# A change to a kernel

A Trainium2 kernel in raw Bass. Each change is traced through the code before it is run; then its result is given, and at the end why.

## The inputs

From the reference program:

~~~python
kernel_name = 'mk_decoder_preln_d4_seqx_r8_3a02b1'
~~~

The reference program's inputs, by name, type and shape:

~~~text
x: float32 [16, 64, 128]
ctx_1024: float32 [16, 64, 128]
mask_Bx1x1xS2_ff0: float32 [16, 1, 1, 64]
L0_attn_w_qkv: float32 [384, 128]
L0_attn_w_proj: float32 [128, 128]
L0_attn_b_proj: float32 [128]
L0_attn_q_gamma: float32 [8]
L0_attn_q_beta: float32 [8]
L0_attn_k_gamma: float32 [8]
L0_attn_k_beta: float32 [8]
L0_xattn_wq: float32 [128, 128]
L0_xattn_wk: float32 [128, 128]
L0_xattn_wv: float32 [128, 128]
L0_xattn_fc_w: float32 [128, 128]
L0_xattn_fc_b: float32 [128]
L0_xattn_rel_table: float32 [511, 16]
L0_ffn_router_weight: float32 [64, 128]
L0_ffn_expert_bias: float32 [64]
L0_ffn_w1: float32 [64, 128, 64]
L0_ffn_w2: float32 [64, 64, 128]
L0_ffn_sw1: float32 [256, 128]
L0_ffn_sw2: float32 [128, 256]
L1_attn_w_qkv: float32 [128, 384]
L1_attn_scale: float32 [16, 1, 1]
L1_attn_w_out: float32 [128, 128]
L1_attn_b_out: float32 [128]
L1_xattn_tgt_bias: float32 [1, 1, 64, 64]
L1_xattn_src_wq: float32 [128, 128]
L1_xattn_src_bq: float32 [128]
L1_xattn_src_wk: float32 [128, 128]
L1_xattn_src_bk: float32 [128]
L1_xattn_src_wv: float32 [128, 128]
L1_xattn_src_bv: float32 [128]
L1_xattn_src_wo: float32 [128, 128]
L1_xattn_src_bo: float32 [128]
L1_xattn_tgt_wq: float32 [128, 128]
L1_xattn_tgt_bq: float32 [128]
L1_xattn_tgt_wk: float32 [128, 128]
L1_xattn_tgt_bk: float32 [128]
L1_xattn_tgt_wv: float32 [128, 128]
L1_xattn_tgt_bv: float32 [128]
L1_xattn_tgt_wo: float32 [128, 128]
L1_xattn_tgt_bo: float32 [128]
L1_xattn_lstm_w: float32 [384, 512]
L1_xattn_lstm_b: float32 [512]
L1_xattn_ffn_w1: float32 [128, 512]
L1_xattn_ffn_b1: float32 [512]
L1_xattn_ffn_w2: float32 [512, 128]
L1_xattn_ffn_b2: float32 [128]
L1_ffn_ln1_g: float32 [128]
L1_ffn_ln1_b: float32 [128]
L1_ffn_Wqkv: float32 [128, 384]
L1_ffn_Wproj: float32 [128, 128]
L1_ffn_ln2_g: float32 [128]
L1_ffn_ln2_b: float32 [128]
L1_ffn_Wgate: float32 [128, 8]
L1_ffn_W1: float32 [8, 128, 512]
L1_ffn_b1: float32 [8, 512]
L1_ffn_W2: float32 [8, 512, 128]
L1_ffn_b2: float32 [8, 128]
L2_attn_W: float32 [128, 128]
L2_attn_b: float32 [128]
L2_xattn_w_q: float32 [128, 128]
L2_xattn_w_k: float32 [128, 128]
L2_xattn_w_v: float32 [128, 128]
L2_xattn_w_o: float32 [128, 128]
L2_ffn_gate_w: float32 [128, 16]
L2_ffn_gate_b: float32 [16]
L2_ffn_ew1: float32 [16, 128, 256]
L2_ffn_ew3: float32 [16, 128, 256]
L2_ffn_ew2: float32 [16, 256, 128]
L2_ffn_sw1: float32 [2, 128, 256]
L2_ffn_sw3: float32 [2, 128, 256]
L2_ffn_sw2: float32 [2, 256, 128]
L3_attn_Wq: float32 [128, 1024]
L3_attn_Wk: float32 [128, 1024]
L3_attn_Wv: float32 [128, 1024]
L3_attn_Wb: float32 [128, 8]
L3_attn_Wa: float32 [128, 8]
L3_attn_A_log: float32 [8]
L3_attn_dt_bias: float32 [8]
L3_attn_Wg: float32 [128, 1024]
L3_attn_o_norm_w: float32 [128]
L3_attn_Wo: float32 [1024, 128]
L3_attn_W_fc: float32 [128, 512]
L3_attn_W_proj: float32 [512, 128]
L3_xattn_Wq: float32 [128, 128]
L3_xattn_bq: float32 [128]
L3_xattn_Wk: float32 [128, 128]
L3_xattn_bk: float32 [128]
L3_xattn_Wv: float32 [128, 128]
L3_xattn_bv: float32 [128]
L3_xattn_Wo: float32 [128, 128]
L3_xattn_bo: float32 [128]
L3_ffn_w_gate: float32 [384, 128]
L3_ffn_w_up: float32 [384, 128]
L3_ffn_w_down: float32 [128, 384]
~~~

## The kernel

This version passes the check below. Parts that the changes do not touch are left out, as marked.

~~~python
from contextlib import ExitStack, contextmanager
import numpy as np
import concourse.bass as bass
from concourse import mybir
ALU = mybir.AluOpType
ACT = mybir.ActivationFunctionType
AX = mybir.AxisListType
F32 = mybir.dt.float32
BF16 = mybir.dt.bfloat16
P = 128
SEQ = 64
BATCH = 16
TOK = BATCH * SEQ
TILES = TOK // P
# ... lines 15 to 18 left out
HALF = 512
# ... lines 20 to 50 left out
    at, out = 0, {}
# ... lines 52 to 98 left out
class Chain:
    def __init__(self, eng, sem, base=0):
        self.eng, self.sem, self.base, self.n = eng, sem, base, 0
    def mark(self, ins):
        ins.then_inc(self.sem, 1)
        self.n += 1
    def join(self):
        self.eng.wait_ge(self.sem, self.base + self.n)
    def step(self, ins):
        self.mark(ins)
        self.join()
# ... lines 110 to 125 stand in the diff
        RW = sb("RW", [P, R_COLS])
        CS = sb("CS", [P, C_COLS])
        X = sb("X", [P, TILES, P])
        XN = sb("XN", [P, TILES, P])
        XR = sb("XR", [P, TILES, P])
        HT = sb("HT", [P, TOK])
        CT = sb("CT", [P, TOK])
        QT = sb("QT", [P, TOK])
        KT = sb("KT", [P, TOK])
        VD = sb("VD", [P, BATCH, HEADS, SLOT])
        identb = sb("identb", [P, P], BF16)
        causalb = sb("causalb", [P, SEQ], BF16)
        strictb = sb("strictb", [P, SEQ], BF16)
        upperb = sb("upperb", [P, P], BF16)
        onesb = sb("onesb", [P, P], BF16)
        pickb = sb("pickb", [P, 32 * P], BF16)
# ... lines 142 to 147 stand in the diff
        def w(name):
            a, n = W_AT[name]
            return WT[:, a:a + n]
        def row(name):
# ... lines 152 to 157 left out
        with phase("loaded", "made") as (block, s):
            @block.sync
            def _(sp):
                sp.dma_start(X[:, :, :], d["x"]).then_inc(s["loaded"], 16)
                sp.dma_start(CS[:, :], d["consts"]).then_inc(s["loaded"], 16)
                sp.dma_start(CT[:, :], d["ctxT"]).then_inc(s["loaded"], 16)
                sp.dma_start(SRC[:, :, :], d["src_bias"]).then_inc(s["loaded"], 16)
            @block.scalar
            def _(act):
                act.dma_start(WT[:, :], d["weights"]).then_inc(s["loaded"], 16)
                act.dma_start(RW[:, :], d["rows"][0:1, :].broadcast_to([P, R_COLS])).then_inc(s["loaded"], 16)
                act.wait_ge(s["loaded"], 96)
            @block.vector
            def _(dve):
                dve.wait_ge(s["loaded"], 96)
                for dst, name in ((identb, "ident"), (causalb, "causal"), (strictb, "strict"),
                                  (upperb, "upper"), (onesb, "ones"), (pickb, "pick")):
# ... lines 175 to 181 stand in the diff
                def _(dve):
                    c = Chain(dve, s["stat"])
                    for t in range(TILES):
                        c.mark(dve.bn_stats(stats[:, t, :], src[:, t, :]))
                    c.join()
                    for t in range(TILES):
                        c.mark(dve.bn_aggr(mv[:, t, :], stats[:, t, :]))
                    c.join()
                    if rms:
                        c.step(dve.tensor_tensor(rstd[:, :], mv[:, :, 0], mv[:, :, 0], ALU.mult))
                        c.step(dve.tensor_tensor(mv[:, :, 1], mv[:, :, 1], rstd[:, :], ALU.add))
                        c.step(dve.memset(mv[:, :, 0], 0.0))
                    c.step(dve.tensor_scalar(rstd[:, :], mv[:, :, 1], eps, None, ALU.add))
                    dve.wait_ge(s["rooted"], 1)
                    c.step(dve.reciprocal(rstd[:, :], rstd[:, :]))
                    for t in range(TILES):
                        dve.tensor_scalar(dst[:, t, :], src[:, t, :], mv[:, t, 0:1], rstd[:, t:t + 1],
                                          ALU.subtract, ALU.mult).then_inc(s["normed"], 1)
                @block.tensor
                def _(pe):
                    for t in range(TILES):
                        pe.wait_ge(s["normed"], t + 1)
                        pe.transpose(PS[:, t // 4, (t % 4) * P:(t % 4 + 1) * P], dst[:, t, :], ident)\
# ... lines 205 to 210 stand in the diff
                        act.wait_ge(s["turned"], 4 * h + 4)
                        o = dstT[:, h * HALF:(h + 1) * HALF]
                        if gain is None:
                            act.activation(o, PS[:, h, :], ACT.Copy).then_inc(s["copied"], 1)
                        else:
                            act.activation(o, PS[:, h, :], ACT.Identity, bias=shift, scale=gain)\
                               .then_inc(s["copied"], 1)
                    act.wait_ge(s["copied"], 2)
        def project(items, values=None):
            twice = BIG[3][:, 1024:3072].rearrange("p (b c k) -> p b c k", b=BATCH, c=2)
            with phase("made", "evac", "twice", "vmade", "vevac") as (block, s):
                @block.scalar
                def _(act):
                    if values:
                        act.activation(twice, values[0][:, :].rearrange("p (b k) -> p b k", b=BATCH).unsqueeze(2)
                                       .broadcast_to([P, BATCH, 2, SEQ]), ACT.Copy).then_inc(s["twice"], 1)
                @block.tensor
                def _(pe):
                    for n, (dst, wt, src, bias, factor) in enumerate(items):
                        if n >= 2:
                            pe.wait_ge(s["evac"], n - 1)
                        for h in range(2):
                            pe.matmul(PS[:, 2 * (n % 2) + h, :], wt, src[:, h * HALF:(h + 1) * HALF],
                                      start=True, stop=True).then_inc(s["made"], 1)
                    if values:
                        src, wv, brow = values
                        pe.wait_ge(s["twice"], 1)
                        for b in range(BATCH):
# ... lines 239 to 243 left out
                            mm.then_inc(s["vmade"], 1)
                def evacuate(eng, n):
                    dst, wt, src, bias, factor = items[n]
                    eng.wait_ge(s["made"], 2 * n + 2)
# ... lines 248 to 250 left out
                def _(dve):
# ... lines 252 to 256 left out
                    if values:
                        em = cst("emask").unsqueeze(1).unsqueeze(3).broadcast_to([P, 4, HEADS, HD])
                        for g in range(BATCH // 4):
                            dve.wait_ge(s["vmade"], 4 * g + 4)
# ... lines 261 to 264 left out
        def token_qk(wq, wk, rotate_norm, factor):
# ... lines 266 to 268 left out
            G = 2 * TILES * HEADS
# ... lines 270 to 274 left out
            with phase("made", "copied", "vec", "rooted", "ready", "turned", "evac") as (block, s):
                @block.tensor
                def _(pe):
                    for t in range(TILES):
# ... lines 279 to 281 left out
                        pe.matmul(o[:, P:2 * P], ht, wk, start=True, stop=True).then_inc(s["made"], 1)
                    pe.wait_ge(s["ready"], 1)
                    for n in range(2):
                        for t in range(TILES):
                            pe.transpose(PS[:, 4 + 2 * n + t // 4, (t % 4) * P:(t % 4 + 1) * P],
                                         QK[:, (2 * t + n) * P:(2 * t + n + 1) * P], ident).then_inc(s["turned"], 1)
                @block.scalar
                def _(act):
                    act.wait_ge(s["made"], TILES)
                    act.activation(QK.rearrange("p (a b) -> p a b", a=4), PS[:, 0:4, :], ACT.Copy).then_inc(s["copied"], 1)
                    if rotate_norm:
                        act.wait_ge(s["vec"], 6)
                        act.activation(rs, va, ACT.Sqrt).then_inc(s["rooted"], 1)
                    for n in range(2):
                        act.wait_ge(s["turned"], TILES * (n + 1))
                        dst = (QT, KT)[n]
                        act.activation(dst[:, :].rearrange("p (a b) -> p a b", a=2), PS[:, 4 + 2 * n:6 + 2 * n, :],
                                       ACT.Copy, scale=factor if n == 0 else 1.0).then_inc(s["evac"], 1)
                    act.wait_ge(s["evac"], 2)
                @block.vector
                def _(dve):
                    c = Chain(dve, s["vec"])
                    dve.wait_ge(s["copied"], 1)
                    if rotate_norm:
# ... lines 306 to 311 left out
                        dve.wait_ge(s["rooted"], 1)
# ... lines 313 to 329 left out
                    dve.tensor_tensor(QK, A, B, ALU.add).then_inc(s["ready"], 1)
# ... lines 331 to 414 left out
                        dve.tensor_copy(SB, PS[:, 7, :].rearrange("p (t k) -> p t k", t=TILES)).then_inc(s["spread"], 1)
# ... lines 416 to 436 left out
                        dve.tensor_tensor(dst[:, t, :], dst[:, t, :], PS[:, 7, P:2 * P], ALU.add).then_inc(s["added"], 1)
# ... lines 438 to 478 left out
                def _(pe):
                    for t in range(TILES):
                        pe.transpose(PS[:, t // 4, (t % 4) * P:(t % 4 + 1) * P], src[:, t, :], ident)\
                          .then_inc(s["turned"], 1)
                @block.scalar
                def _(act):
                    for h in range(2):
                        act.wait_ge(s["turned"], 4 * h + 4)
                        act.activation(dstT[:, h * HALF:(h + 1) * HALF], PS[:, h, :], ACT.Copy).then_inc(s["copied"], 1)
                    act.wait_ge(s["copied"], 2)
# ... lines 489 to 529 left out
                def _(act):
                    if kind == "sigmoid":
                        act.wait_ge(s["logits"], TILES)
                        act.activation(SCORE, logits, ACT.Sigmoid).then_inc(s["scored"], 1)
                    else:
                        act.wait_ge(s["vec"], 3)
                        act.activation(SCORE, SCORE, ACT.Exp).then_inc(s["scored"], 1)
# ... lines 537 to 569 left out
                        dve.sem_inc(s["masked"], 1)
# ... lines 571 to 585 left out
                    dve.tensor_copy(MASKB, MASK).then_inc(s["masked"], 1)
# ... lines 587 to 597 left out
        def experts(srcT, names, units, chunks, func, bias, dst):
# ... lines 599 to 603 left out
            gated = len(names) == 3
# ... lines 605 to 610 left out
            def pipeline(eng, hidden, output):
# ... lines 612 to 622 left out
                last = units // 2 - 1
                both((last, 1), (last, 0))
                both(None, (last, 1))
            with phase("w1_even", "w1_odd", "w2_even", "w2_odd", "made", "acted", "ready", "ymade", "added") as (block, s):
# ... lines 627 to 640 left out
                    pe.sem_inc(s["made"], 2 * STEPS)
                    pe.sem_inc(s["ymade"], 4)
# ... lines 643 to 670 left out
                        act.sem_inc(s["ready"], 2)
# ... lines 672 to 686 left out
                def _(dve):
                    dve.sem_inc(s["added"], 2)
                    if gated:
                        dve.sem_inc(s["ready"], 2)
# ... lines 691 to 694 left out
                            dve.tensor_tensor(o, o, PS[:, 2 * (step % 2) + 1, :], ALU.mult).then_inc(s["ready"], 1)
                    def output(i, u, h):
# ... lines 697 to 699 left out
                        for t in range(4 * h, 4 * h + 4):
                            ins = dve.scalar_tensor_tensor(
# ... lines 702 to 718 left out
                def _(sp):
                    sp.dma_start(B2, d["L1f_b2"]).then_inc(s["loaded"], 16)
# ... lines 721 to 732 left out
                def _(act):
                    act.wait_ge(s["turned"], 1)
                    act.activation(GT.rearrange("p (a b) -> p a b", a=2), PS[0:8, 0:2, :], ACT.Copy).then_inc(s["copied"], 1)
                @block.vector
                def _(dve):
                    c = Chain(dve, s["vec"])
                    both = lambda a: a[:, :, :].rearrange("p (a t) f -> p a (t f)", a=2)
                    c.step(dve.tensor_tensor(both(X), both(X), both(XR), ALU.add))
                    dve.wait_ge(s["made"], 1)
                    c.step(dve.tensor_tensor(both(X), both(X), PS[:, 2:4, :], ALU.add))
# ... lines 743 to 770 left out
                def _(act):
                    act.wait_ge(s["vec"], 2)
                    act.activation(WW, WW, ACT.Tanh).then_inc(s["exped"], 1)
                    act.wait_ge(s["exped"], 1)
                    act.activation(WW, WW, ACT.Exp).then_inc(s["exped"], 1)
# ... lines 776 to 792 left out
        def l0_ffn():
# ... lines 794 to 804 left out
                def _(pe):
                    pe.wait_ge(s["vec"], 2)
                    for t in range(TILES):
                        mm = pe.transpose(PS[:, t // 4, (t % 4) * P:(t % 4 + 1) * P], G2[:, t * P:(t + 1) * P], ident)
                    mm.then_inc(s["turned"], 1)
# ... lines 810 to 832 left out
            halves = lambda a: a.rearrange("p (a b) -> p a b", a=2)
# ... lines 834 to 838 left out
                def _(sp):
                    with sp.Fori(0, UNITS // 2) as i:
                        for u in range(2):
                            e = i * 2 + u
                            sp.wait_ge(s["ymade"], e * 8 + 8)
                            for name, buf in (("L0f_w1", W1), ("L0f_w2", W2)):
                                sp.dma_start(buf[u], d[name][:, bass.ts(e, n)]).then_inc(loaded[u], 16)
                @block.tensor
                def _(pe):
                    pe.sem_inc(s["ymade"], 16)
# ... lines 849 to 912 left out
                    dve.sem_inc(s["ready"], 1)
# ... lines 914 to 924 left out
                    dve.tensor_tensor(x, x, PS[:, 0:2, :], ALU.add).then_inc(s["added"], 1)
                    dve.wait_ge(s["added"], 1)
        def l1_xattn():
# ... lines 928 to 930 left out
                def _(pool):
                    pool.memset(XR[:, :, :], 0.0).then_inc(s["zeroed"], 1)
# ... lines 933 to 943 left out
            G = [BIG[1][:, 1280 + i * 128:1280 + i * 128 + 5 * BATCH] for i in range(2)]
# ... lines 945 to 958 left out
                def _(pool):
                    pool.memset(HS[:, 0:BATCH], 0.0).then_inc(s["zeroed"], 1)
                    pool.memset(G[0][:, 64:80], 0.0).then_inc(s["zeroed"], 1)
                    pool.tensor_scalar(WH[:, 0:3 * P], w("L1x_wh")[:, 0:3 * P], 0.5, None, ALU.mult).then_inc(s["zeroed"], 1)
                    pool.tensor_copy(WH[:, 3 * P:4 * P], w("L1x_wh")[:, 3 * P:4 * P]).then_inc(s["zeroed"], 1)
# ... lines 964 to 973 left out
            with phase("gates", "gfree", "acted", "cell", "tanhed", "hidden") as (block, s):
# ... lines 975 to 1001 left out
                def _(dve):
                    dve.sem_inc(s["hidden"], 1)
# ... lines 1004 to 1018 left out
            with phase("made", "evac", "ymade", "based", "added") as (block, s):
                @block.tensor
                def _(pe):
                    for c in range(4):
                        if c >= 2:
                            pe.wait_ge(s["evac"], 2 * (c - 1))
                        for h in range(2):
                            pe.matmul(PS[:, 2 * (c % 2) + h, :], w("L1x_w1")[:, c * P:(c + 1) * P],
                                      HS[:, BATCH + h * HALF:BATCH + (h + 1) * HALF], start=True, stop=True)\
                              .then_inc(s["made"], 1)
                    pe.wait_ge(s["evac"], 8)
                    for t in range(TILES):
# ... lines 1031 to 1033 left out
                        mm.then_inc(s["ymade"], 1)
                @block.scalar
                def _(act):
                    for c in range(4):
                        for h in range(2):
                            act.wait_ge(s["made"], 2 * c + h + 1)
                            o = RR[c].rearrange("p (b s) -> p s b", b=BATCH)[:, h * 32:(h + 1) * 32, :]
                            act.activation(o, PS[:, 2 * (c % 2) + h, :].rearrange("p (s b) -> p s b", b=BATCH), ACT.Relu,
                                           scale=0.5, bias=w("c_L1x_b1")[:, c:c + 1]).then_inc(s["evac"], 1)
                @block.gpsimd
                def _(pool):
                    pool.tensor_tensor(X[:, :, :], X[:, :, :],
                                       row("L1x_b2").unsqueeze(1).broadcast_to([P, TILES, P]), ALU.add)\
                        .then_inc(s["based"], 1)
                @block.vector
                def _(dve):
                    dve.wait_ge(s["based"], 1)
                    for h in range(2):
                        dve.wait_ge(s["ymade"], 4 * h + 4)
                        x = X[:, 4 * h:4 * h + 4, :].rearrange("p t f -> p (t f)")
                        dve.tensor_tensor(x, x, PS[:, 4 + h, :], ALU.add).then_inc(s["added"], 1)
                    dve.wait_ge(s["added"], 2)
        EXTRA = sb("EXTRA", [P, 6 * TOK])
        tiles = lambda a: a.rearrange("p (t f) -> p t f", t=TILES)
        halves = lambda a: a.rearrange("p (a b) -> p a b", a=2)
        half = lambda a, g: a[:, g * HALF:(g + 1) * HALF]
        square = lambda g, t: PS[:, g, (t % 4) * P:(t % 4 + 1) * P]
        each = lambda a: a.unsqueeze(1).broadcast_to([P, TILES, P])
        def delta_heads():
            H, LV = 8, 5
            W4 = BIG[3]
            part = lambda buf, i: buf[:, i * TOK:(i + 1) * TOK]
            SIL = BIG[0][:, :].rearrange("p (t n f) -> p t n f", t=TILES, n=4)
            QH, KH, KBH, GAM = (part(BIG[1], i) for i in range(4))
            LT, AT, XX, XXT = (part(BIG[2], i) for i in range(4))
            WO, YY, CC, KB, GU, GW = (part(EXTRA, i) for i in range(6))
# ... lines 1070 to 1073 left out
            BETA, G, Z, E1, NA, U, SP, T1 = (steps(small[:, 128 + 64 * i:192 + 64 * i]) for i in range(8))
            RS = small[:, 700:716].rearrange("p (t n) -> p t n", t=TILES)
            RO = small[:, 720:728]
            EA = small[:, 730:738]
            SQ2 = small[:, 1024:3072].rearrange("p (t n f) -> p t n f", t=TILES, n=2)
            with phase("loaded", "made", "vec", "acted") as (block, s):
                @block.sync
                def _(sp):
                    sp.dma_start(W4[:, :], d["L3a_w"]).then_inc(s["loaded"], 16)
                    sp.dma_start(WO, d["L3a_wo"]).then_inc(s["loaded"], 16)
                    sp.wait_ge(s["loaded"], 32)
                @block.tensor
                def _(pe):
                    for t in range(TILES):
                        a = W_AT["L3a_b"][0]
                        mm = pe.matmul(PS[:, 0, t * 16:(t + 1) * 16], HT[:, t * P:(t + 1) * P], WT[:, a:a + 16],
                                       start=True, stop=True)
                    mm.then_inc(s["made"], 1)
                @block.scalar
                def _(act):
                    act.wait_ge(s["made"], 1)
                    act.activation(LG, PS[:, 0, 0:128].rearrange("p (t n) -> p t n", t=TILES), ACT.Copy).then_inc(s["acted"], 1)
                    act.wait_ge(s["acted"], 1)
                    act.activation(BETA, LG[:, :, 0:8], ACT.Sigmoid).then_inc(s["acted"], 1)
                    act.activation(EA, row("L3a_Alog"), ACT.Exp).then_inc(s["acted"], 1)
                    act.wait_ge(s["vec"], 2)
                    act.activation(E1, NA, ACT.Exp).then_inc(s["acted"], 1)
                    act.wait_ge(s["vec"], 3)
                    act.activation(SP, U, ACT.Ln).then_inc(s["acted"], 1)
                @block.vector
                def _(dve):
# ... lines 1105 to 1116 left out
                    c.step(dve.scalar_tensor_tensor(out=T1, in0=T1, scalar=1.0, in1=E1, op0=ALU.add, op1=ALU.mult))
                    c.step(dve.tensor_scalar(U, E1, 0.01, None, ALU.is_lt))
                    c.step(dve.tensor_tensor(T1, T1, U, ALU.mult))
                    c.step(dve.tensor_scalar(U, U, -1.0, 1.0, ALU.mult, ALU.add))
                    c.step(dve.tensor_tensor(SP, SP, U, ALU.mult))
# ... lines 1122 to 1151 stand in the diff
                            mm.then_inc(s["turned"], 1)
                        at("tcopied", 3)
                        at("decayed", 1)
                        for bank, o in ((6, KBH), (0, QH)):
                            for t in range(TILES):
                                c = slice(t * P, (t + 1) * P)
                                mm = pe.matmul(square(bank + t // 4, t), KH[:, c], o[:, c], start=True, stop=True)
                            mm.then_inc(s["inner"], 1)
                        at("level0", 1)
                        for t in range(TILES):
                            mm = pe.transpose(square(2 + t // 4, t), tiles(XXT)[:, t, :], ident)
                        mm.then_inc(s["other"], 1)
                        at("xcopied", 1)
                        at("attn", 1)
                        for l in range(1, LV):
# ... lines 1167 to 1210 stand in the diff
                        for g in range(2):
                            at("ocopied", g + 1)
                            for t in range(4 * g, 4 * g + 4):
# ... lines 1214 to 1232 stand in the diff
                        at("other", 1)
                        act.activation(halves(XX), PS[:, 2:4, :], ACT.Copy).then_inc(s["xcopied"], 1)
                        for l in range(1, LV):
                            for g in range(2):
                                at("ymade", 2 * (l - 1) + g + 1)
                                act.activation(half(YY, g), PS[:, g, :], ACT.Copy).then_inc(s["ycopied"], 1)
# ... lines 1239 to 1264 stand in the diff
                            else:
                                at("ymade", 2 * (l - 1))
# ... lines 1267 to 1292 stand in the diff
                        dve.tensor_tensor(halves(LT), PS[:, 6:8, :], halves(GAM), ALU.mult).then_inc(s["lower"], 1)
                        at("lower", 1)
                        a = C_AT["level"][0]
                        c.step(dve.tensor_tensor(tiles(XXT), tiles(LT), each(CS[:, a:a + P]), ALU.mult))
                        dve.tensor_tensor(tiles(XXT), each(ident), tiles(XXT), ALU.subtract).then_inc(s["level0"], 1)
                        at("inner", 2)
                        dve.tensor_tensor(halves(AT), PS[:, 0:2, :], halves(GAM), ALU.mult).then_inc(s["attn"], 1)
                        at("level0", 1)
# ... lines 1301 to 1326 stand in the diff
                            for t in range(4 * g, 4 * g + 4):
# ... lines 1328 to 1339 stand in the diff
            delta_heads()
            normalize(XR, XN, HT, 1e-6, rms=True)
            RR = [BIG[2][:, c * TOK:(c + 1) * TOK] for c in range(4)]
            with phase("made", "rect", "evac", "ymade", "added") as (block, s):
                @block.tensor
                def _(pe):
                    for c in range(4):
                        if c >= 2:
                            pe.wait_ge(s["rect"], c - 1)
                        for h in range(2):
                            mm = pe.matmul(PS[:, 2 * (c % 2) + h, :], w("L3a_fc")[:, c * P:(c + 1) * P],
                                           HT[:, h * HALF:(h + 1) * HALF], start=True, stop=True)
                        mm.then_inc(s["made"], 1)
                    pe.wait_ge(s["evac"], 4)
                    for t in range(TILES):
# ... lines 1355 to 1357 left out
                        mm.then_inc(s["ymade"], 1)
                @block.scalar
                def _(act):
                    for c in range(4):
                        act.wait_ge(s["made"], c + 1)
                        act.activation(halves(RR[c]), PS[:, 2 * (c % 2):2 * (c % 2) + 2, :], ACT.Relu).then_inc(s["rect"], 1)
                        act.wait_ge(s["rect"], c + 1)
                        act.activation(RR[c], RR[c], ACT.Square).then_inc(s["evac"], 1)
                @block.vector
                def _(dve):
                    whole = lambda a: a[:, :, :].rearrange("p t f -> p (t f)")
                    dve.tensor_tensor(whole(X), whole(X), whole(XR), ALU.add).then_inc(s["added"], 1)
                    dve.wait_ge(s["added"], 1)
                    for h in range(2):
                        dve.wait_ge(s["ymade"], 4 * h + 4)
                        x = X[:, 4 * h:4 * h + 4, :].rearrange("p t f -> p (t f)")
                        dve.tensor_tensor(x, x, PS[:, 4 + h, :], ALU.add).then_inc(s["added"], 1)
                    dve.wait_ge(s["added"], 3)
        def l3_ffn():
# ... lines 1377 to 1387 left out
            with phase("vec", "turned", "copied") as (block, s):
# ... lines 1389 to 1401 left out
                def _(pe):
                    pe.wait_ge(s["vec"], 8)
                    for n in range(9):
                        mm = pe.transpose(PS[:, n // 4, (n % 4) * P:(n % 4 + 1) * P], WF[:, n * P:(n + 1) * P], ident)
                    mm.then_inc(s["turned"], 1)
                @block.scalar
                def _(act):
                    act.wait_ge(s["turned"], 1)
                    act.activation(WD[:, 0:1024].rearrange("p (a b) -> p a b", a=2), PS[:, 0:2, :], ACT.Copy)\
                        .then_inc(s["copied"], 1)
                    act.activation(WD[:, 1024:1152], PS[:, 2, 0:P], ACT.Copy).then_inc(s["copied"], 1)
            def quantize(items, after=None):
                with phase("vec", "pooled") as (block, s):
                    @block.gpsimd
                    def _(pool):
                        pool.wait_ge(s["vec"], 1)
                        n = len(items)
                        a = items[0][2]
                        pool.partition_all_reduce(SC[:, 6:6 + n], SC[:, a:a + n], P, bass.bass_isa.ReduceOp.max)\
                            .then_inc(s["pooled"], 1)
# ... lines 1422 to 1438 left out
            with phase("made", "copied") as (block, s):
                @block.tensor
                def _(pe):
                    for n in range(6):
# ... lines 1443 to 1447 left out
                        mm.then_inc(s["made"], 1)
                @block.scalar
                def _(act):
                    for n in range(6):
                        act.wait_ge(s["made"], n + 1)
                        o = (GT if n < 3 else UP)[:, (n % 3) * TOK:(n % 3 + 1) * TOK]
                        act.activation(halves(o), PS[:, 2 * (n % 4):2 * (n % 4) + 2, :], ACT.Copy).then_inc(s["copied"], 1)
# ... lines 1455 to 1457 left out
                def _(act):
                    act.activation(SG, GT, ACT.Sigmoid).then_inc(s["signed"], 1)
# ... lines 1460 to 1468 left out
            with phase("vec") as (block, s):
                @block.vector
                def _(dve):
                    dve.tensor_tensor(UP, UP, GT, ALU.mult).then_inc(s["vec"], 1)
            quantize([(UP, UP, 0)])
            with phase("ymade", "added") as (block, s):
                @block.tensor
                def _(pe):
                    for t in range(TILES):
                        for c in range(3):
                            mm = pe.matmul(square(t // 4, t), UP[:, c * TOK + t * P:c * TOK + (t + 1) * P],
                                           WD[:, (6 + c) * P:(7 + c) * P], start=c == 0, stop=c == 2)
                    mm.then_inc(s["ymade"], 1)
                @block.vector
                def _(dve):
                    dve.wait_ge(s["ymade"], 1)
                    x = X[:, :, :].rearrange("p (a t) f -> p a (t f)", a=2)
                    dve.tensor_tensor(x, x, PS[:, 0:2, :], ALU.add).then_inc(s["added"], 1)
# ... lines 1487 to 1489 left out
                def _(sp):
                    sp.dma_start(out, X[:, :, :]).then_inc(s["stored"], 16)
                    sp.wait_ge(s["stored"], 16)
# ... lines 1493 to 1504 left out
                def _(sp):
                    for b in range(PER):
                        sp.dma_start(REL[b * SEQ:(b + 1) * SEQ, :, :], d["rel"]).then_inc(s["rel"], 16)
                    sp.wait_ge(s["rel"], 32)
# ... lines 1509 to 1521 left out
            project([(QT, w("L3x_q"), HT, w("c_L3x_bq"), HD ** -0.5), (KT, w("L3x_k"), CT, w("c_L3x_bk"), 1.0)],
                    (CT, w("L3x_v"), row("L3x_v")))
            attend(w("L3x_o"), X, None, row("L3x_o"))
        blocks = [l0_attn, l0_xattn, l0_ffn, l1_attn, l1_xattn, l1_ffn, l2_attn, l2_xattn, l2_ffn, l3_attn, l3_xattn, l3_ffn]
# ... lines 1526 to 1531 stand in the diff
    W["L0a_qkv"] = g["L0_attn_w_qkv"].T
    W["L0a_o"] = g["L0_attn_w_proj"].T
    W["L0x_q"], W["L0x_k"], W["L0x_v"], W["L0x_o"] = (g["L0_xattn_" + n].T for n in ("wq", "wk", "wv", "fc_w"))
    W["L0f_router"] = g["L0_ffn_router_weight"].T
# ... lines 1536 to 1607 left out
~~~

## The check

Each version is built for the chip and then run in the instruction-level simulator with its race detector on. The run must end, and the outputs must be finite and agree with the reference within bounds. A version can fail by a data race, a semaphore race, a deadlock, NaN or inf, wrong values, a read of memory that it has not written, or a refusal by the build. The simulator fills memory that was never written with NaN and refuses most reads of bytes that still belong to an earlier tile.

## Change 1, to the kernel above

~~~diff
--- before.py
+++ after.py
@@ -110,16 +110,18 @@
 def decoder_kernel(nc, d, out, first=0, last=12):
     ctx = ExitStack()
     uid = [0]
+    used = []
     def sb(name, shape, dt=F32):
         return ctx.enter_context(nc.sbuf_tensor(name, shape, dt))
     @contextmanager
     def phase(*names):
         uid[0] += 1
         sems = [nc.alloc_semaphore(f"{n}_{uid[0]}") for n in names]
+        if used:
+            nc.clear_and_free_semaphores(used.pop())
         with nc.Block() as block:
             yield block, dict(zip(names, sems))
-        nc.clear_and_free_semaphores(sems)
-        nc.all_engine_barrier()
+        used.append(sems)
     with ctx:
         PS = ctx.enter_context(nc.psum_tensor("PS", [P, 8, HALF], F32))
         WT = sb("WT", [P, W_COLS])
@@ -142,6 +144,7 @@
         stats = sb("stats", [P, TILES, 6])
         mv = sb("mv", [P, TILES, 2])
         rstd = sb("rstd", [P, TILES])
+        idle = sb("idle", [P, 1])
         SRC = sb("SRC", [2, TILES, SEQ])
         BIG = [sb(f"BIG{i}", [P, 4096]) for i in range(4)]
         REL = BIG[3][:, 0:1024].rearrange("p (h k) -> p h k", h=HEADS)
@@ -175,7 +178,8 @@
                     dve.tensor_copy(dst[:, :], cst(name)).then_inc(s["made"], 1)
                 dve.tensor_copy(VD[:, :, :, HD],
                                 cst("emask").unsqueeze(1).broadcast_to([P, BATCH, HEADS])).then_inc(s["made"], 1)
-                dve.wait_ge(s["made"], 7)
+                dve.memset(idle[:, :], 0.0).then_inc(s["made"], 1)
+                dve.wait_ge(s["made"], 8)
         def normalize(src, dst, dstT, eps, gain=None, shift=None, rms=False):
             with phase("stat", "rooted", "normed", "turned", "copied") as (block, s):
                 @block.vector
@@ -205,6 +209,7 @@
                           .then_inc(s["turned"], 1)
                 @block.scalar
                 def _(act):
+                    act.activation(idle[:, :], idle[:, :], ACT.Sqrt)
                     act.wait_ge(s["stat"], 2 * TILES + (4 if rms else 1))
                     act.activation(rstd[:, :], rstd[:, :], ACT.Sqrt).then_inc(s["rooted"], 1)
                     for h in range(2):
@@ -1122,30 +1127,36 @@
                     c.step(dve.tensor_tensor(SP, SP, T1, ALU.add))
                     c.step(dve.scalar_tensor_tensor(out=SP, in0=Z, scalar=0.0, in1=SP, op0=ALU.max, op1=ALU.add))
                     c.step(dve.scalar_tensor_tensor(out=G, in0=SP, scalar=-1.0, in1=wide(EA), op0=ALU.mult, op1=ALU.mult))
-            per = dict(projected=8, silued=8, squared=1, rooted=2, scaled=1, beta_k=1, spread=1, pairs=1, decayed=1,
-                       turned=3, tcopied=3, inner=2, lower=1, level0=1, other=1, xcopied=1, attn=1, masked=LV,
-                       ymade=8, ycopied=8, corrected=8, subbed=8, zmade=2, zcopied=2, wmade=2, wcopied=2, vmade=2,
-                       delta=2, mixed=2, gated=1, summed=1, onormed=2, oturned=2, ocopied=2, out=2, added=2, vec=33)
-            with phase(*per) as (block, s):
+            per = dict(projected=8, silued=8, squared=1, summed=1, qk_rooted=1, q_scaled=1, k_scaled=1, beta_k=1,
+                       spread=1, pairs=1, decayed=1, turned=3, tcopied=3, inner=2, lower=1, level0=1, other=1,
+                       xcopied=1, attn=1, masked=LV, ymade=8, ycopied=8, x_corrected=6, t_corrected=8, x_subbed=6,
+                       t_subbed=8, zmade=2, zcopied=2, wmade=2, wcopied=2, vmade=2, delta=2, mixed=2, gated=1,
+                       mean_squares=1, o_rooted=1, onormed=2, oturned=2, ocopied=2, out=2, added=2)
+            FRONT, REST = 4, 25
+            with phase(*per, "vec") as (block, s):
                 def waits(eng, h):
                     return lambda name, n: eng.wait_ge(s[name], h * per[name] + n)
-                @block.tensor
-                def _(pe):
-                    with pe.Fori(0, H) as h:
-                        at = waits(pe, h)
-                        for t in range(TILES):
-                            at("silued", t + 1)
-                            pe.matmul(PS[:, t % 4, :], HT[:, t * P:(t + 1) * P], W4[:, bass.ts(h, HALF)],
-                                      start=True, stop=True).then_inc(s["projected"], 1)
-                        at("spread", 1)
+                def all_heads(eng, head):
+                    with eng.Fori(0, H - 1) as h:
+                        head(h, True)
+                    head(H - 1, False)
+                @block.tensor
+                def _(pe):
+                    def project_tile(h, t):
+                        if t >= 2:
+                            waits(pe, h)("silued", t - 1)
+                        pe.matmul(PS[:, 6 + t % 2, :], HT[:, t * P:(t + 1) * P], W4[:, bass.ts(h, HALF)],
+                                  start=True, stop=True).then_inc(s["projected"], 1)
+                    def pairs(h):
+                        waits(pe, h)("spread", 1)
+                        waits(pe, h)("silued", TILES)
                         for g in range(2):
                             mm = pe.matmul(PS[:, 6 + g, :], cst("tri_str"), half(GU, g), start=True, stop=True)
                         mm.then_inc(s["pairs"], 1)
-                        at("scaled", 1)
-                        at("silued", TILES + 4)
-                        for n in range(3):
-                            if n == 2:
-                                at("beta_k", 1)
+                    def head(h, more):
+                        at = waits(pe, h)
+                        for n, ready in enumerate(("q_scaled", "k_scaled", "beta_k")):
+                            at(ready, 1)
                             for t in range(TILES):
                                 src = tiles(KB)[:, t, :] if n == 2 else SIL[:, t, n, :]
                                 mm = pe.transpose(square(2 * n + t // 4, t), src, ident)
@@ -1167,44 +1178,62 @@
                             at("masked", l)
                             for g in range(2):
                                 if l > 1:
-                                    at("subbed", 2 * (l - 2) + g + 1)
+                                    at("x_subbed", 2 * (l - 2) + g + 1)
                                 for t in range(4 * g, 4 * g + 4):
                                     mm = pe.matmul(square(g, t), tiles(CC)[:, t, :], tiles(XX)[:, t, :],
                                                    start=True, stop=True)
                                 mm.then_inc(s["ymade"], 1)
                             for g in range(2):
                                 at("ycopied", 2 * (l - 1) + g + 1)
+                                if l > 1:
+                                    at("t_subbed", 2 * (l - 2) + g + 1)
+                                if l < LV - 1:
+                                    for t in range(4 * g, 4 * g + 4):
+                                        mm = pe.matmul(square(2 + g, t), tiles(XXT)[:, t, :], tiles(YY)[:, t, :],
+                                                       start=True, stop=True)
+                                    mm.then_inc(s["x_corrected"], 1)
                                 for t in range(4 * g, 4 * g + 4):
-                                    pe.matmul(square(2 + g, t), tiles(XXT)[:, t, :], tiles(YY)[:, t, :],
-                                              start=True, stop=True)
                                     mm = pe.matmul(square(4 + g, t), tiles(YY)[:, t, :], tiles(XXT)[:, t, :],
                                                    start=True, stop=True)
-                                mm.then_inc(s["corrected"], 1)
-                        at("masked", LV)
+                                mm.then_inc(s["t_corrected"], 1)
                         for g in range(2):
-                            at("subbed", 2 * (LV - 2) + g + 1)
+                            at("t_subbed", 2 * (LV - 2) + g + 1)
                             for t in range(4 * g, 4 * g + 4):
                                 mm = pe.matmul(square(g, t), tiles(XXT)[:, t, :], SIL[:, t, 2, :], start=True, stop=True)
                             mm.then_inc(s["zmade"], 1)
+                        if more:
+                            project_tile(h + 1, 0)
+                            project_tile(h + 1, 1)
+                        at("masked", LV)
                         for g in range(2):
                             at("zcopied", g + 1)
                             for t in range(4 * g, 4 * g + 4):
                                 mm = pe.matmul(square(2 + g, t), tiles(CC)[:, t, :], tiles(YY)[:, t, :],
                                                start=True, stop=True)
                             mm.then_inc(s["wmade"], 1)
+                        if more:
+                            project_tile(h + 1, 2)
+                            project_tile(h + 1, 3)
                         for g in range(2):
                             at("wcopied", g + 1)
                             for t in range(4 * g, 4 * g + 4):
                                 mm = pe.matmul(square(4 + g, t), tiles(XXT)[:, t, :], tiles(XX)[:, t, :],
                                                start=True, stop=True)
                             mm.then_inc(s["vmade"], 1)
+                        if more:
+                            project_tile(h + 1, 4)
+                            project_tile(h + 1, 5)
                         for g in range(2):
                             at("delta", g + 1)
                             for t in range(4 * g, 4 * g + 4):
                                 mm = pe.matmul(square(g, t), tiles(AT)[:, t, :], tiles(YY)[:, t, :], start=True, stop=True)
                             mm.then_inc(s["mixed"], 1)
+                        if more:
+                            project_tile(h + 1, 6)
+                            project_tile(h + 1, 7)
+                            pairs(h + 1)
                         for g in range(2):
-                            at("onormed", g + 3)
+                            at("onormed", g + 1)
                             for t in range(4 * g, 4 * g + 4):
                                 mm = pe.transpose(square(2 + g, t), OO[:, t, :], ident)
                             mm.then_inc(s["oturned"], 1)
@@ -1214,19 +1243,24 @@
                                 mm = pe.matmul(square(4 + g, t), tiles(XX)[:, t, :], WO[:, bass.ts(h, P)],
                                                start=True, stop=True)
                             mm.then_inc(s["out"], 1)
-                @block.scalar
-                def _(act):
-                    act.sem_inc(s["silued"], 4)
-                    with act.Fori(0, H) as h:
+                    for t in range(TILES):
+                        project_tile(0, t)
+                    pairs(0)
+                    all_heads(pe, head)
+                @block.scalar
+                def _(act):
+                    def silu(h, first, last):
+                        for t in range(first, last):
+                            waits(act, h)("projected", t + 1)
+                            act.activation(BIG[0][:, t * HALF:(t + 1) * HALF], PS[:, 6 + t % 2, :], ACT.Silu)\
+                                .then_inc(s["silued"], 1)
+                    def root_and_decay(h):
+                        waits(act, h)("summed", 1)
+                        act.activation(RS, RS, ACT.Sqrt).then_inc(s["qk_rooted"], 1)
+                        waits(act, h)("pairs", 1)
+                        act.activation(halves(GAM), PS[:, 6:8, :], ACT.Exp).then_inc(s["decayed"], 1)
+                    def head(h, more):
                         at = waits(act, h)
-                        for t in range(TILES):
-                            at("projected", t + 1)
-                            act.activation(BIG[0][:, t * HALF:(t + 1) * HALF], PS[:, t % 4, :], ACT.Silu)\
-                                .then_inc(s["silued"], 1)
-                        at("summed", 1)
-                        act.activation(RS, RS, ACT.Sqrt).then_inc(s["rooted"], 1)
-                        at("pairs", 1)
-                        act.activation(halves(GAM), PS[:, 6:8, :], ACT.Exp).then_inc(s["decayed"], 1)
                         for n, o in enumerate((QH, KH, KBH)):
                             at("turned", n + 1)
                             act.activation(halves(o), PS[:, 2 * n:2 * n + 2, :], ACT.Copy).then_inc(s["tcopied"], 1)
@@ -1239,26 +1273,39 @@
                         for g in range(2):
                             at("zmade", g + 1)
                             act.activation(half(YY, g), PS[:, g, :], ACT.Copy).then_inc(s["zcopied"], 1)
+                        if more:
+                            silu(h + 1, 0, 2)
                         for g in range(2):
                             at("wmade", g + 1)
                             act.activation(half(XX, g), PS[:, 2 + g, :], ACT.Copy).then_inc(s["wcopied"], 1)
-                        at("vec", per["vec"] - 1)
-                        act.activation(RO, RO, ACT.Sqrt).then_inc(s["rooted"], 1)
+                        if more:
+                            silu(h + 1, 2, TILES)
+                        at("mean_squares", 1)
+                        act.activation(RO, RO, ACT.Sqrt).then_inc(s["o_rooted"], 1)
                         for g in range(2):
                             at("oturned", g + 1)
                             act.activation(half(XX, g), PS[:, 2 + g, :], ACT.Copy).then_inc(s["ocopied"], 1)
+                        if more:
+                            root_and_decay(h + 1)
+                    silu(0, 0, TILES)
+                    root_and_decay(0)
+                    all_heads(act, head)
                 @block.gpsimd
                 def _(pool):
-                    with pool.Fori(0, H) as h:
-                        at = waits(pool, h)
+                    def spread(h):
                         pool.tensor_tensor(tiles(GU), each(cst("tri_inc")),
                                            G[:, :, bass.ds(h, 1)].broadcast_to([P, TILES, P]), ALU.mult)\
                             .then_inc(s["spread"], 1)
-                        at("silued", TILES + 4)
-                        pool.tensor_tensor(SQ2, SIL[:, :, 0:2, :], SIL[:, :, 0:2, :], ALU.mult).then_inc(s["squared"], 1)
-                        at("onormed", 2)
+                    def square_low(h):
+                        waits(pool, h)("silued", 4)
+                        pool.tensor_tensor(SQ2[:, 0:4], SIL[:, 0:4, 0:2, :], SIL[:, 0:4, 0:2, :], ALU.mult)\
+                            .then_inc(s["squared"], 1)
+                    def gates(h):
+                        waits(pool, h)("silued", TILES)
                         pool.tensor_tensor(tiles(GW), SIL[:, :, 3, :], each(row("L3a_norm")), ALU.mult)\
                             .then_inc(s["gated"], 1)
+                    def head(h, more):
+                        at = waits(pool, h)
                         for l in range(1, LV + 1):
                             if l == 1:
                                 at("lower", 1)
@@ -1267,26 +1314,41 @@
                             a = C_AT["level"][0] + l * P
                             pool.tensor_tensor(tiles(CC), tiles(LT), each(CS[:, a:a + P]), ALU.mult)\
                                 .then_inc(s["masked"], 1)
-                @block.vector
-                def _(dve):
-                    dve.sem_inc(s["onormed"], 2)
-                    with dve.Fori(0, H) as h:
+                        if more:
+                            spread(h + 1)
+                            square_low(h + 1)
+                            at("onormed", 2)
+                            gates(h + 1)
+                    spread(0)
+                    square_low(0)
+                    gates(0)
+                    all_heads(pool, head)
+                @block.vector
+                def _(dve):
+                    col = lambda a: a.broadcast_to([P, TILES, P])
+                    beta = lambda h: col(BETA[:, :, bass.ds(h, 1)])
+                    def square_high(h):
+                        waits(dve, h)("silued", TILES)
+                        return dve.tensor_tensor(SQ2[:, 4:8], SIL[:, 4:8, 0:2, :], SIL[:, 4:8, 0:2, :], ALU.mult)
+                    def scale(h, c):
                         at = waits(dve, h)
-                        c = Chain(dve, s["vec"], h * per["vec"])
-                        col = lambda a: a.broadcast_to([P, TILES, P])
                         at("squared", 1)
                         c.step(dve.tensor_reduce(RS, SQ2, AX.X, ALU.add))
                         dve.tensor_scalar(RS, RS, 1e-6, None, ALU.add).then_inc(s["summed"], 1)
-                        at("rooted", 1)
+                        at("qk_rooted", 1)
                         c.step(dve.reciprocal(RS, RS))
-                        c.mark(dve.scalar_tensor_tensor(out=SIL[:, :, 0, :], in0=SIL[:, :, 0, :], scalar=float(P) ** -0.5,
-                                                        in1=col(RS[:, :, 0:1]), op0=ALU.mult, op1=ALU.mult))
+                        dve.scalar_tensor_tensor(out=SIL[:, :, 0, :], in0=SIL[:, :, 0, :], scalar=float(P) ** -0.5,
+                                                 in1=col(RS[:, :, 0:1]), op0=ALU.mult, op1=ALU.mult)\
+                            .then_inc(s["q_scaled"], 1)
                         dve.tensor_tensor(SIL[:, :, 1, :], SIL[:, :, 1, :], col(RS[:, :, 1:2]), ALU.mult)\
-                            .then_inc(s["scaled"], 1)
-                        at("scaled", 1)
-                        b = col(BETA[:, :, bass.ds(h, 1)])
-                        dve.tensor_tensor(tiles(KB), SIL[:, :, 1, :], b, ALU.mult).then_inc(s["beta_k"], 1)
-                        c.mark(dve.tensor_tensor(SIL[:, :, 2, :], SIL[:, :, 2, :], b, ALU.mult))
+                            .then_inc(s["k_scaled"], 1)
+                    def weigh(h, c):
+                        waits(dve, h)("k_scaled", 1)
+                        dve.tensor_tensor(tiles(KB), SIL[:, :, 1, :], beta(h), ALU.mult).then_inc(s["beta_k"], 1)
+                        c.mark(dve.tensor_tensor(SIL[:, :, 2, :], SIL[:, :, 2, :], beta(h), ALU.mult))
+                    def head(h, more):
+                        at = waits(dve, h)
+                        c = Chain(dve, s["vec"], h * (FRONT + REST) + FRONT)
                         at("decayed", 1)
                         c.step(dve.tensor_tensor(tiles(GAM), tiles(GAM), each(cst("tri_inc")), ALU.mult))
                         at("inner", 1)
@@ -1301,26 +1363,36 @@
                         at("xcopied", 1)
                         for l in range(1, LV):
                             for g in range(2):
-                                at("corrected", 2 * (l - 1) + g + 1)
-                                c.mark(dve.tensor_tensor(half(XX, g), half(XX, g), PS[:, 2 + g, :], ALU.subtract))
+                                n = 2 * (l - 1) + g
+                                if l < LV - 1:
+                                    at("x_corrected", n + 1)
+                                    if l > 1:
+                                        at("x_subbed", n - 1)
+                                    dve.tensor_tensor(half(XX, g), half(XX, g), PS[:, 2 + g, :], ALU.subtract)\
+                                        .then_inc(s["x_subbed"], 1)
+                                at("t_corrected", n + 1)
+                                if l > 1:
+                                    at("t_subbed", n - 1)
                                 dve.tensor_tensor(half(XXT, g), half(XXT, g), PS[:, 4 + g, :], ALU.subtract)\
-                                    .then_inc(s["subbed"], 1)
-                                at("subbed", 2 * (l - 1) + g + 1)
+                                    .then_inc(s["t_subbed"], 1)
                         for g in range(2):
                             at("vmade", g + 1)
                             dve.tensor_tensor(half(YY, g), half(YY, g), PS[:, 4 + g, :], ALU.subtract).then_inc(s["delta"], 1)
-                        at("mixed", 2)
-                        for t in range(TILES):
-                            c.mark(dve.bn_stats(stats[:, t, :], square(t // 4, t)))
+                        for g in range(2):
+                            at("mixed", g + 1)
+                            for t in range(4 * g, 4 * g + 4):
+                                c.mark(dve.bn_stats(stats[:, t, :], square(t // 4, t)))
                         c.join()
                         dve.memset(small[:, 740:741], 0.0)
                         for t in range(TILES):
                             c.mark(dve.bn_aggr(mv[:, t, :], stats[:, t, :]))
                         c.join()
                         c.step(dve.tensor_tensor(RO, mv[:, :, 0], mv[:, :, 0], ALU.mult))
-                        c.step(dve.scalar_tensor_tensor(out=RO, in0=mv[:, :, 1], scalar=1e-6, in1=RO,
-                                                        op0=ALU.add, op1=ALU.add))
-                        at("rooted", 2)
+                        dve.scalar_tensor_tensor(out=RO, in0=mv[:, :, 1], scalar=1e-6, in1=RO,
+                                                 op0=ALU.add, op1=ALU.add).then_inc(s["mean_squares"], 1)
+                        if more:
+                            c.mark(square_high(h + 1))
+                        at("o_rooted", 1)
                         c.step(dve.reciprocal(RO, RO))
                         at("gated", 1)
                         for g in range(2):
@@ -1328,12 +1400,22 @@
                                 ins = dve.scalar_tensor_tensor(out=OO[:, t, :], in0=square(g, t), scalar=RO[:, t:t + 1],
                                                                in1=tiles(GW)[:, t, :], op0=ALU.mult, op1=ALU.mult)
                             ins.then_inc(s["onormed"], 1)
+                        if more:
+                            scale(h + 1, c)
                         for g in range(2):
                             at("out", g + 1)
                             x = XR[:, 4 * g:4 * g + 4, :].rearrange("p t f -> p (t f)")
                             dve.tensor_tensor(x, x, PS[:, 4 + g, :], ALU.add).then_inc(s["added"], 1)
                         at("added", 2)
-                        assert c.n == per["vec"]
+                        if more:
+                            weigh(h + 1, c)
+                        assert c.n == REST - 5 + (FRONT if more else 0), c.n
+                    c = Chain(dve, s["vec"])
+                    c.step(square_high(0))
+                    scale(0, c)
+                    weigh(0, c)
+                    assert c.n == FRONT
+                    all_heads(dve, head)
         def l3_attn():
             normalize(X, XR, HT, 1e-5)
             normalize(XR, XN, HT, 1e-6, rms=True)
@@ -1526,6 +1608,7 @@
         for f in blocks[first:last]:
             f()
         store()
+        nc.clear_and_free_semaphores(used.pop())
 def pack(inputs):
     g = {k: np.asarray(v) for k, v in inputs.items()}
     W = {}
~~~

### Trace

1. Hunks in order.
 - `phase`: the clear of a phase's semaphores moves to the start of the next phase; the trailing `all_engine_barrier` goes.
 - `idle` [P,1] is added, with a memset on Vector and `made` 7 → 8.
 - `normalize`: one extra Sqrt on `idle`, with no semaphore.
 - `delta_heads` `per`: new names; `vec` leaves the dict; `FRONT, REST = 4, 25`.
 - PE: projections move to banks 6 and 7 and are spread over the previous head; x and t corrections are counted apart.
 - ScalarE: Silu and the decay of head h+1 run inside head h.
 - GpSimd: `spread`, `square_low` and `gates` run one head ahead.
 - VectorE: `square_high`, `scale` and `weigh` run one head ahead; the chain base becomes `h * (FRONT + REST) + FRONT`.
 - The end of the kernel clears the last phase's semaphores.

2. Can the late clear meet a live semaphore? Phase k+1 allocates its own semaphores first, then clears phase k's, then opens its Block. Phase k's numbers are free for phase k+2 only, and the exit of block k+1 lies between. The old code cleared straight after the Block exit, with nothing printed between, so its safety already rested on that exit joining the engines. `used` holds one list at a time, so `pop` is matched by one `append`.

3. `idle`: who writes it before the first Sqrt? `dve.memset(idle[:, :], 0.0)` does, and the counts are 6 copies + 1 emask copy + 1 = 8, equal to `wait_ge(s["made"], 8)`. Each later Sqrt reads what the previous one wrote on the same engine. Between them ScalarE runs `act.wait_ge(s["copied"], 2)`, met by later instructions of a queue that the Trainium skill (PSUM page) calls strict FIFO. Sqrt of 0 is 0, so no NaN arises.

4. Banks 6 and 7 on PE. Tile t ≥ 2 waits `silued` ≥ 8h+t-1, so tile t-2 has been read out of bank 6+t%2. Tiles 0 and 1 of head h+1 have no such wait. The earlier users there are `inner` for KBH, read by Vector in the `lower` multiply; GpSimd waits `lower` before mask 1 and PE waits `masked` before this point. `pairs` waits `silued` for all 8 tiles, and the next `inner` waits `decayed`. Closed.

5. Banks 0 to 5 across heads. Transposes n=0 take banks 0 and 1, whose last reader is `onormed`, waited to 2. Transposes n=1 take banks 2 and 3, read by `ocopied`, waited to 2. Transposes n=2 take banks 4 and 5, read by the XR add; PE waits `beta_k`, and `weigh(h + 1, c)` follows `at("added", 2)`. That closes all six.

6. Level loop, LV=5, so l = 1..4. `x_corrected` and `x_subbed` occur for l = 1..3, two each: 6, as in `per`. `t_corrected` and `t_subbed` occur 8 times. At l=1 there is no subbed wait, and `xcopied` and `attn` cover banks 2, 3, 0 and 1. At l=3, g=1 the product waits `x_subbed` ≥ 4. At l=4 it waits `x_subbed` 5 and 6, the last ones made. `zmade` waits `t_subbed` 7 and 8. XX after l=4 is only overwritten by `wcopied`, so skipping its last correction loses nothing.

7. Silu of head h+1 overwrites SIL while head h runs. Its value columns are read by `zmade`, which ScalarE waits to 2 before `silu(h + 1, 0, 2)`. The gate columns are read by `gates(h)`, queued on GpSimd ahead of that head's masks, which PE waits for before `zmade`; each Q7 core is strict FIFO, so the masks finish after that read. Closed.

8. Could the cross-head interleaving itself lock up? In head 0, ScalarE does zcopied, Silu 0 and 1, wcopied, Silu 2 to 7, then `mean_squares`. PE projects tiles 2 and 3 after `wmade`, 4 and 5 after `vmade`, and 6 and 7 after `mixed`, each needing only a Silu already reachable. Vector's `square_high(1)` needs `silued` 16, which needs nothing later from Vector. `scale(1, c)` needs `qk_rooted`, which ScalarE reaches after `ocopied`, itself after `onormed`, already issued. No cycle here.

9. `vec` counts. The only increments are `c.mark` and `c.step` on Vector.
 - Prologue: `square_high` 1, reduce 1, reciprocal 1, V scaling mark 1: total 4, matching `assert c.n == FRONT`.
 - Head with `more`: GAM 1, XXT 1, `bn_stats` 8, `bn_aggr` 8, RO product 1, `square_high` mark 1, RO reciprocal 1, then `scale` 2 and `weigh` 1: 24.
 - Last head: 20.
 - The assert is `c.n == REST - 5 + (FRONT if more else 0)`: 20+4 = 24 and 20. It passes at build time.

10. Is the base consistent with 24 per head? `c = Chain(dve, s["vec"], h * (FRONT + REST) + FRONT)` gives a stride of 4+25 = 29.
 - Head 0: base 4, value 4 on entry. The GAM step waits 5 and gets 5. The last join in `scale(1, c)` waits 4+23 = 27 and gets 27; after the `weigh` mark the value settles at 28.
 - Head 1: base 33, value 28. `c.step(dve.tensor_tensor(tiles(GAM), ...))` raises it to 29, and `join` waits `33 + 1 = 34`.
 - Middle head 3: base 91 against a value of 4+72 = 76.
 - Last head, 7: base 207 against 4+168 = 172.
 The shortfall grows by 5 per head.

11. Could another increment supply the missing five? The waiting engine is Vector itself, and only its later instructions raise `vec`. The other engines' blocks in this phase contain no `s["vec"]`; ScalarE's old `at("vec", ...)` became `mean_squares`. The old stride of 33 agrees with the old count: 24 + 1 for q scaling + 8 for XX subtractions + 1 for the RO sum - 1 for `square_high` = 33. So the old base was exact and the new one is not.

12. Consequence: Vector stops at the first join of head 1. `inner`'s results are never consumed, `lower` is not raised, GpSimd waits on `lower`, PE on `level0` and ScalarE on `other`. The `Fori` never ends.

13. Weighing: the phase clear, `idle`, the banks, SIL and the level counts all close. The stride of 29 against 24 increments fails on every schedule, at head 1, with nothing found to fail before it. The forecast is a hang in the third layer's delta attention.

Verdict before the run: it deadlocks (chance of passing: 3 in 100).

### Result

The version deadlocked.

~~~text
DeadlockException: Deadlock detected!
simulate(): machine quiescent with 23 timeline(s) still parked — deadlock:
  core 0 I-10925: parked on SemWait { wait: SyncWait { sync_type: semaphore, id: 145, ant_name: Some("vec_48"), wait_mode: sem_ge_reg, wait_value: None, wait_reg: Some("DVE_tmp_9172") }, receive_overhead_ns: 11 }
  core 0 I-8385: parked on SemWait { wait: SyncWait { sync_type: semaphore, id: 108, ant_name: Some("level0_48"), wait_mode: sem_ge_reg, wait_value: None, wait_reg: Some("PE_tmp_8333") }, receive_overhead_ns: 29 }
[cut]
~~~

## Trying a fix

Steps 9 to 11 found this: `vec_48`, parked on VectorE, is the chain's join with stride 29 against 24 increments per head; `level0_48`, parked on PE, follows from it. The message is cut after these two. `REST` must be 20, with its assert matching.

~~~diff
--- before.py
+++ after.py
@@ -1133,5 +1133,5 @@
                        t_subbed=8, zmade=2, zcopied=2, wmade=2, wcopied=2, vmade=2, delta=2, mixed=2, gated=1,
                        mean_squares=1, o_rooted=1, onormed=2, oturned=2, ocopied=2, out=2, added=2)
-            FRONT, REST = 4, 25
+            FRONT, REST = 4, 20
             with phase(*per, "vec") as (block, s):
                 def waits(eng, h):
@@ -1410,5 +1410,5 @@
                         if more:
                             weigh(h + 1, c)
-                        assert c.n == REST - 5 + (FRONT if more else 0), c.n
+                        assert c.n == REST + (FRONT if more else 0), c.n
                     c = Chain(dve, s["vec"])
                     c.step(square_high(0))
~~~

Head h then starts at 4 + 24h, which is the value that the prologue and h full heads leave; the last head ends at 192. The assert still checks 24 and 20 exactly. No other wait or count changes. The remaining risk is a race that the deadlock hid in heads 1 to 7, chiefly Silu overwriting gate columns after GpSimd's `gates`, or in later phases with the moved clear. Chance of passing: 88 in 100.

The patched version passed the check.

The pass confirms the arithmetic of the stride and shows no second fault behind the hang in the simulator; the patched version was not run on a chip. The patch cures the fault: it adds no order and gives up no overlap or other part of the change. Writing the base as `h * (FRONT + REST - 5) + FRONT` would serve as well. The assert edit was not tested alone: it only keeps the build's check in step with the new `REST`.

## Why change 1 failed

A wait for every increment made so far, whose base advances by more per trip than the increments made in a trip, cannot be met after the first trip when only the waiting engine, stopped at that wait, raises the count. Before the change, `per["vec"]` set both the base and `assert c.n == per["vec"]`, so a wrong total failed the build. The `- 5` parted the check from the base.

A chip would hang too: the wait is in the program, and the Trainium skill's page on hangs lists unsatisfiable semaphore waits as a cause. The failing version was not run on one.

The trace in hindsight. The trace's forecast was right: step 10 decided it, with the count of step 9 and the search of step 11 for another source of increments. Their totals recount.

Step 7 holds on its order: `gates(h)` is issued in the prologue or at the end of head h - 1, in either case ahead of head h's masks, and PE waits for masks 1 to 4 before `zmade`.

One slip is in step 13: "the third layer's" should read L3's, which is the fourth layer in `blocks`. The patched version's pass settles the doubts of steps 2 to 8 for the simulator only.

To carry over. When a loop's semaphore waits use a per-trip base, count the increments of one full trip and compare them with the stride itself, especially where an assert adjusts the constant before comparing.
